# A change to a kernel

A Trainium2 kernel in Tile. Each change is traced through the code before it is run; then its result is given, and at the end why.

## The inputs

From the reference program:

~~~python
kernel_name = 'mk_adaln_d2_jaxref_r8_4d150e'
~~~

The reference program's inputs, by name, type and shape:

~~~text
L0_attn_x: float32 [4, 1024, 128]
L0_attn_qkv_w: float32 [384, 128]
L0_attn_out_w: float32 [128, 128]
L0_attn_out_b: float32 [128]
L0_ffn_router_w: float32 [8, 128]
L0_ffn_expert_w1: float32 [8, 512, 128]
L0_ffn_expert_b1: float32 [8, 512]
L0_ffn_expert_w2: float32 [8, 128, 512]
L0_ffn_expert_b2: float32 [8, 128]
L0_c: float32 [4, 128]
L0_wmod: float32 [128, 768]
L1_attn_in_proj_w: float32 [384, 128]
L1_attn_in_proj_b: float32 [384]
L1_attn_out_proj_w: float32 [128, 128]
L1_attn_out_proj_b: float32 [128]
L1_attn_Qp_w: float32 [64, 128]
L1_attn_Qp_b: float32 [64]
L1_attn_Kp_w: float32 [64, 128]
L1_attn_Kp_b: float32 [64]
L1_attn_Vp_w: float32 [128, 128]
L1_attn_Vp_b: float32 [128]
L1_attn_lam: float32 []
L1_attn_ff1_w: float32 [512, 128]
L1_attn_ff1_b: float32 [512]
L1_attn_ff2_w: float32 [128, 512]
L1_attn_ff2_b: float32 [128]
L1_attn_ln1_g: float32 [128]
L1_attn_ln1_b: float32 [128]
L1_attn_ln2_g: float32 [128]
L1_attn_ln2_b: float32 [128]
L1_ffn_Wr: float32 [128, 8]
L1_ffn_W1: float32 [8, 128, 512]
L1_ffn_b1: float32 [8, 512]
L1_ffn_W2: float32 [8, 512, 128]
L1_ffn_b2: float32 [8, 128]
L1_c: float32 [4, 128]
L1_wmod: float32 [128, 768]
~~~

## The kernel

This version passes the check below. Parts that the changes do not touch are left out, as marked.

~~~python
import math
from contextlib import ExitStack
import concourse.bass as bass
import concourse.tile as tile
from concourse import mybir
from concourse.masks import make_causal_mask, make_identity, make_upper_triangular
from concourse._compat import with_exitstack
F32 = mybir.dt.float32
AF = mybir.ActivationFunctionType
ALU = mybir.AluOpType
AX = mybir.AxisListType
PSUM = bass.MemoryType.PSUM
P = 128
B, T, C = 4, 1024, 128
NT = T // P
NH = T // 512
E, FF, NK = 8, 512, 4
H, DH, R = 16, 8, 64
G = 4
KK = int(T * 0.2)
CAP = int(T / E * 1.25)
PLACES = (384, CAP)
PARTS = (3, 2)
FAR = 65536.0
EPS = 1e-5
MASKED = -3.0e38
KEY_MIN, KEY_PAD, KEY_CHOSEN = -88.0, -1000.0, -2000.0
SEEK, AIM, DEV = 5, KK - 8, 0.8532
MID = float(T - (AIM + KK))
WIDE, STAY = 0.5, 0.85
ROWS = ["out_b", "vp_b", "ff2_b", "ln1_g", "ln1_b", "ln2_g", "ln2_b"]
@with_exitstack
def kernel_body(ctx: ExitStack, tc: tile.TileContext, a: dict, out: bass.AP):
    nc = tc.nc
    const = ctx.enter_context(tc.tile_pool(name="const", bufs=1))
    small = ctx.enter_context(tc.tile_pool(name="small", bufs=2))
    early_ctx = ExitStack()
    early = early_ctx.enter_context(tc.tile_pool(name="early", bufs=1))
    def load(name, shape, src, eng, pool=const):
        t = pool.tile(shape, F32, name=name)
        eng.dma_start(out=t, in_=src)
        return t
    x = const.tile([P, B, NT, C], F32, name="x")
# ... lines 44 to 68 left out
    o_w = const.tile([P, C], F32, name="o_w")
# ... lines 70 to 85 left out
    ident = const.tile([P, P], F32, name="ident")
    make_identity(nc, ident)
    causal = early.tile([P, P], F32, name="causal")
    make_causal_mask(nc, causal, mask_val=MASKED)
    earlier = const.tile([P, P], F32, name="earlier")
    make_upper_triangular(nc, earlier, diag=False)
    ones = const.tile([P, P], F32, name="ones")
    nc.gpsimd.memset(ones, 1.0)
    mhalf = const.tile([P, NT], F32, name="mhalf")
    nc.gpsimd.memset(mhalf, -0.5)
    halves = const.tile([P, NT], F32, name="halves")
    nc.gpsimd.memset(halves, 0.5)
    place = const.tile([P, 4, 8], F32, name="place")
# ... lines 99 to 101 left out
    for l in range(2):
        base.append(const.tile([P, E], F32, name=f"base{l}"))
        for e in range(E):
            nc.vector.memset(base[l][:, e : e + 1], float(e * PLACES[l] + 1))
    zero = early.tile([P, 256], F32, name="zero")
# ... lines 107 to 109 left out
    flags = const.tile([P, 2, B, NT], F32, name="flags")
    nc.vector.memset(flags, 0.0)
    ninth = const.tile([P, 1], F32, name="ninth")
# ... lines 113 to 116 left out
    sig = const.tile([P, 1], F32, name="sig")
# ... lines 118 to 120 left out
    osig = const.tile([P, 1], F32, name="osig")
# ... lines 122 to 124 left out
    with tc.tile_pool(name="mod", bufs=2) as mp, tc.tile_pool(
        name="mod_ps", bufs=2, space=PSUM
    ) as mps:
        for l in range(2):
            wm = mp.tile([P, 6 * C], F32, name="wm")
            nc.sync.dma_start(out=wm, in_=a[f"wmod{l}"])
            sg = mp.tile([P, B], F32, name="sg")
            nc.scalar.activation(sg, cT[l], AF.Sigmoid)
            sc = mp.tile([P, B], F32, name="sc")
            nc.vector.tensor_mul(sc, sg, cT[l])
            pc = mps.tile([P, 6, B], F32, name="pc")
# ... lines 136 to 139 left out
            cl = const.tile([P, 6, B], F32, name=f"cols{l}")
            nc.vector.tensor_copy(cl, pc)
            for k in (1, 4):
                nc.vector.tensor_scalar_add(cl[:, k, :], cl[:, k, :], 1.0)
            cols.append(cl)
            br = (const if l else early).tile([P, B, 4 if l else 2, C], F32, name=f"brow{l}")
            for b in range(B):
                scb = mp.tile([P, P], F32, name="scb")
                nc.vector.tensor_copy(scb, sc[:, b : b + 1].to_broadcast([P, P]))
                pr = mps.tile([P, 2, 512], F32, name="pr")
# ... lines 150 to 153 left out
                for slot, src in ((0, pr[:, 0, 256:384]), (1, pr[:, 1, 128:256])):
                    sgn = mp.tile([P, C], F32, name="sgn")
                    nc.vector.tensor_scalar(sgn, src, 0.0, 2.0, ALU.is_ge, ALU.mult)
                    ab = mp.tile([P, C], F32, name="ab")
# ... lines 158 to 162 left out
                if l:
                    nc.vector.tensor_copy(br[:, b, 2, :], pr[:, 0, 0:128])
                    nc.vector.tensor_scalar_add(br[:, b, 3, :], pr[:, 0, 128:256], 1.0)
            brow.append(br)
    brow0 = tc.dram_tile([P, B * 2 * C], F32, name="brow0_")
    nc.sync.dma_start(out=brow0[:], in_=brow[0].rearrange("p b s c -> p (b s c)"))
    def expert_weights(l, wpool):
        w1 = wpool.tile([P, E, FF], F32, tag="w1", name=f"w1_{l}")
        w2 = wpool.tile([P, E, NK, C], F32, tag="w2", name=f"w2_{l}")
        for e in range(E):
            if l == 0:
                nc.sync.dma_start(out=w1[:, e], in_=a["w1_0"][:, e])
                nc.sync.dma_start(out=w2[:, e], in_=a["w2_0"][:, e])
            else:
                nc.sync.dma_start(out=w1[:, e], in_=a["w1_1"][e])
                nc.sync.dma_start(
                    out=w2[:, e], in_=a["w2_1"][e].rearrange("(k p) c -> p k c", p=P)
                )
        return w1, w2
    def run(*parts):
        for part in parts:
            for _ in part:
                pass
    def normalized(dst, src, name):
        n = src.shape[1]
        st = small.tile([P, n, 6], F32, tag="ln_st", name=f"st_{name}")
        mv = small.tile([P, n, 2], F32, tag="ln_mv", name=f"mv_{name}")
# ... lines 190 to 195 left out
        ve = small.tile([P, n], F32, tag="ln_ve", name=f"ve_{name}")
        nc.vector.tensor_scalar_add(ve, mv[:, :, 1], EPS)
        rs = small.tile([P, n], F32, tag="ln_rs", name=f"rs_{name}")
# ... lines 199 to 204 left out
    free = {e: 0.0 for e in "PADG"}
    def spend(*ops, after=None):
        t = free["P"] if after is None else after
        for e, us in ops:
            if e == "-":
                t += us
            else:
                t = free[e] = max(free[e], t) + us
            t += 0.1
        return t
    class Part:
        def __init__(self, pieces, count=1, first=-1.0, last=-1.0, after=None):
            self.pieces, self.count, self.first, self.last = pieces, count, first, last
            self.after = after
            self.done, self.ready, self.wants, self.over = 0, 0.0, "", False
        def fits(self):
            t = free["P"]
            return not (
                self.over
                or self.ready > t
                or (self.after is not None and not self.after.over)
                or ("A" in self.wants and free["A"] > t + 1.35)
                or ("D" in self.wants and free["D"] > t + 1.5)
                or ("G" in self.wants and free["G"] > t + 1.0)
            )
        def go(self):
            said = next(self.pieces, None)
            if said is None:
                self.over = True
                return
            self.wants, *ops = said
            self.ready = spend(*ops)
            if "!" in self.wants:
                self.ready = 0.0
            self.done += 1
        def finish(self):
            while not self.over:
                self.go()
        def lag(self, at):
            if self.last < 0:
                return 1000.0
            return (at - self.first) / (self.last - self.first) * self.count - self.done
    def drain(parts):
        while any(not p.over for p in parts):
            now = next((p for p in parts if p.fits()), None)
            if now is None:
                free["P"] += 0.2
            else:
                now.go()
    def half(h):
        return slice(h * 512, (h + 1) * 512)
    def fours(h):
        return slice(4 * h, 4 * h + 4)
    def normal(dst, src, name):
        mv = small.tile([P, NT, 2], F32, tag=f"mv_{name[:2]}", name=f"mv_{name}")
        bn = small.tile([P, NT, 6], F32, tag=f"st_{name[:2]}", name=f"st_{name}")
# ... lines 261 to 266 left out
        rs = small.tile([P, NT], F32, tag=f"rs_{name[:2]}", name=f"rs_{name}")
# ... lines 268 to 270 left out
        nb = small.tile([P, NT], F32, tag=f"nb_{name[:2]}", name=f"nb_{name}")
        nc.vector.scalar_tensor_tensor(nb, mv[:, :, 0], -1.0, rs, ALU.mult, ALU.mult)
        for i in range(NT):
# ... lines 274 to 277 left out
            if i % 4 == 3:
                yield "A", ("D", 0.2 if i < 4 else 0.0), ("A", 1.15)
    def by_gpsimd(op, t, r):
        for h in range(NH):
            op(t[:, fours(h), :], t[:, fours(h), :], r(h))
    def rows_of(r, n=NT):
        return r.unsqueeze(1).to_broadcast([P, n, C])
    def transposed(dst, src, ps, name, scale=None, shift=None):
        for h in range(NH):
            pt = ps.tile([P, 4, P], F32, tag="ms", name=f"pt_{name}{h}")
            for k in range(4):
                nc.tensor.transpose(pt[:, k, :], src[:, 4 * h + k, :], ident)
            d = dst[:, h * 512 : (h + 1) * 512]
            s = pt.rearrange("p k t -> p (k t)")
            if scale is None:
                nc.scalar.copy(d, s)
            else:
                nc.scalar.activation(d, s, AF.Identity, bias=shift, scale=scale)
    def routed(l, b, hT, wgt, wgtT, pool, ps, places=None):
        pl = ps.tile([P, NT, E], F32, tag="ms", name=f"pl{l}{b}")
# ... lines 298 to 301 left out
        def new(tag, shape):
            return pool.tile(shape, F32, tag=tag, name=f"{tag}_{l}{b}")
        def wide(v):
            return v.unsqueeze(2).to_broadcast([P, NT, E])
# ... lines 306 to 334 left out
        if l == 0:
# ... lines 336 to 338 left out
            nc.vector.reciprocal(rd, s2)
        else:
            nc.vector.reciprocal(rd, z)
        yield "D", ("D", 1.1)
        pp = None
        if l == 1 or places is not None:
# ... lines 345 to 349 left out
            pp = ps.tile([P, NT, E], F32, tag="ms", name=f"pp{b}")
# ... lines 351 to 357 left out
        nc.vector.tensor_mul(wgt, sel_e, wide(rd))
        if places is not None:
            into, outof, both = places
            full = new("r_full", [P, NT, E])
# ... lines 362 to 387 left out
        for h in range(NH):
            pw = ps.tile([P, 4, P], F32, tag="ms", name=f"pw{l}{b}{h}")
# ... lines 390 to 395 left out
    def experts(l, w1, w2, act, run=""):
        with tc.tile_pool(name=f"ffn{l}{run}", bufs=2) as fp, tc.tile_pool(
            name=f"ffn_ps{l}{run}", bufs=2, space=PSUM
        ) as ps, tc.tile_pool(name=f"ffn_ps1{l}{run}", bufs=1, space=PSUM) as ps1:
            hTs, wgts, wgtTs = [], [], []
            for b in range(B):
                xn = fp.tile([P, NT, C], F32, tag="xn", name=f"xn{l}{b}")
                normalized(xn, x[:, b], f"f{l}{b}")
                hT = fp.tile([P, T], F32, tag="hT", bufs=B, name=f"hT{l}{b}")
# ... lines 405 to 408 left out
                wgt = fp.tile([P, NT, E], F32, tag="wgt", bufs=B, name=f"wgt{l}{b}")
                wgtT = fp.tile([E, T], F32, tag="wgtT", bufs=B, name=f"wgtT{l}{b}")
                for _ in routed(l, b, hT, wgt, wgtT, fp, ps):
                    pass
                hTs.append(hT)
                wgts.append(wgt)
                wgtTs.append(wgtT)
            def up(b, h, e):
                hid = fp.tile([P, NK, 512], F32, tag="hid", bufs=3, name=f"hid{l}{b}{h}{e}")
                for k in range(NK):
                    ph = ps.tile([P, 512], F32, tag="ph", bufs=3, name=f"ph{l}{b}{h}{e}{k}")
                    nc.tensor.matmul(
                        ph, lhsT=w1[:, e, k * P : (k + 1) * P],
                        rhs=hTs[b][:, h * 512 : (h + 1) * 512], start=True, stop=True,
                    )
                    nc.scalar.activation(
                        hid[:, k, :], ph, act, bias=b1[l][:, e * NK + k : e * NK + k + 1]
                    )
                return hid
            def down(b, h, e, hid, acc):
                py = ps.tile([P, 4, C], F32, tag="py", name=f"py{l}{b}{h}{e}")
                for i in range(4):
                    for k in range(NK):
                        nc.tensor.matmul(
                            py[:, i, :], lhsT=hid[:, k, i * P : (i + 1) * P],
                            rhs=w2[:, e, k, :], start=(k == 0), stop=(k == NK - 1),
                        )
                for i in range(4):
# ... lines 437 to 440 left out
            def begin(b, h):
                acc = fp.tile([P, 4, C], F32, tag="acc", name=f"acc{l}{b}{h}")
                pb = ps1.tile([P, 4, C], F32, tag="pb", name=f"pb{l}{b}{h}")
                for i in range(4):
                    t0 = (4 * h + i) * P
                    nc.tensor.matmul(
                        pb[:, i, :], lhsT=wgtTs[b][:, t0 : t0 + P], rhs=b2[l],
                        start=True, stop=True,
                    )
                nc.vector.tensor_copy(acc, pb)
                return acc
            def end(b, h, acc):
                xs = x[:, b, 4 * h : 4 * h + 4, :]
                nc.gpsimd.tensor_mul(acc, acc, rows_of(brow[l][:, b, 1, :], 4))
                nc.gpsimd.tensor_add(xs, xs, acc)
                if l == 1:
                    t0 = b * T + h * 512
                    nc.sync.dma_start(
                        out=out[t0 : t0 + 512].rearrange("(i p) c -> p i c", p=P), in_=xs
                    )
# ... lines 461 to 473 left out
    def empty(l):
        for b in range(B):
            n = E * PLACES[l] * C // (P * 256)
            nc.sync.dma_start(
                out=sent[l][b].rearrange("(p n r) c -> p n (r c)", p=P, n=n),
                in_=zero.unsqueeze(1).to_broadcast([P, n, 256]),
            )
    def dispatched(l, b, fp, ps):
        xn = fp.tile([P, NT, C], F32, tag="xn", name=f"xn{l}{b}")
        normalized(xn, x[:, b], f"f{l}{b}")
        yield
        hT = fp.tile([P, T], F32, tag="hTf", bufs=1, name=f"hT{l}{b}")
# ... lines 486 to 490 left out
        wgt = fp.tile([P, NT, E], F32, tag="wgt", name=f"wgt{l}{b}")
        into = fp.tile([P, NT, 2], mybir.dt.int32, tag="into", name=f"into{l}{b}")
        outof = fp.tile([P, NT, 2], mybir.dt.int32, tag="outof", bufs=3, name=f"outof{l}{b}")
        both = fp.tile([P, NT, 2], F32, tag="both", bufs=3, name=f"both{l}{b}")
# ... lines 495 to 508 left out
    def worked(l, b, w1, w2, b2r, act, fp, ps):
# ... lines 510 to 512 left out
        def up(e):
            got = fp.tile([P, m, C], F32, tag="got", bufs=3, name=f"got{l}{b}{e}")
# ... lines 515 to 518 left out
            pt = ps.tile([P, m, p], F32, tag="ms", name=f"ptg{l}{b}{e}")
            for i in range(m):
                nc.tensor.transpose(pt[:, i, :], got[:p, i, :], ident[:p, :p])
            hs = fp.tile([P, n], F32, tag="hs", name=f"hs{l}{b}{e}")
# ... lines 523 to 526 left out
            hid = fp.tile([P, NK, n], F32, tag="hid", name=f"hid{l}{b}{e}")
            for k in range(NK):
                ph = ps.tile([P, n], F32, tag="ph", name=f"ph{l}{b}{e}{k}")
# ... lines 530 to 536 left out
        def down(e):
            hid = hid_of.pop(e)
            py = ps.tile([P, m, C], F32, tag="ms", name=f"py{l}{b}{e}")
# ... lines 540 to 545 left out
            y = fp.tile([P, m, C], F32, tag="y", name=f"y{l}{b}{e}")
# ... lines 547 to 558 left out
    def gathered(l, b, fp):
        outof, both = told[l, b]
        for h in range(NH):
            acc = fp.tile([P, 4, C], F32, tag="acc", name=f"acc{l}{b}{h}")
            for i in range(4):
                ys = [fp.tile([P, C], F32, tag="ys", bufs=8, name=f"ys{l}{b}{h}{i}{k}") for k in range(2)]
# ... lines 565 to 591 left out
    def placed(l, act):
        with tc.tile_pool(name=f"w{l}", bufs=1) as wpool, tc.tile_pool(
            name=f"f{l}", bufs=2
        ) as fp, tc.tile_pool(name=f"f{l}_ps", bufs=4, space=PSUM) as ps:
            w1, w2 = expert_weights(l, wpool)
            b2r = wpool.tile([P, E, C], F32, name=f"b2r{l}")
            nc.scalar.dma_start(
                out=b2r,
                in_=a[f"b2_{l}"].rearrange("(o e) c -> o e c", o=1).to_broadcast([P, E, C]),
            )
            run(dispatched(l, 0, fp, ps))
            for b in range(B):
                if b + 1 < B:
                    run(dispatched(l, b + 1, fp, ps))
                run(worked(l, b, w1, w2, b2r, act, fp, ps))
                if b:
                    run(gathered(l, b - 1, fp))
            run(gathered(l, B - 1, fp))
    sent_by = {}
    def sent_out(b, xn, turn, fp, ps):
        yield from normal(xn, x[:, b], "f1")
        hT = turn()
        for h in range(NH):
            pt = ps.tile([P, 4, P], F32, tag="ms", name=f"ptf{b}{h}")
# ... lines 616 to 620 left out
            )
            yield "!" if h == 0 else "", ("P", 1.1), ("A", 0.7)
        wgt = fp.tile([P, NT, E], F32, tag="wgt", name=f"wgt1{b}")
        into = fp.tile([P, NT, 2], mybir.dt.int32, tag="into", name=f"into1{b}", bufs=2)
        outof = fp.tile([P, NT, 2], mybir.dt.int32, tag="outof", bufs=B, name=f"outof1{b}")
        both = fp.tile([P, NT, 2], F32, tag="both", bufs=B, name=f"both1{b}")
        yield from routed(1, b, hT, wgt, None, fp, ps, (into, outof, both))
        for i in range(NT):
            for k in range(2):
# ... lines 630 to 638 left out
                tc.add_to_no_dep_group(f"sent{b}", to.ins)
                sent_by.setdefault(b, []).append(to.ins)
            yield "", ("G", 2.1)
        told[1, b] = outof, both
    def worked_on(b, w1, w2, b2r, fp, psb, ps):
# ... lines 644 to 646 left out
        def load(e):
            gots[e] = fp.tile([P, m, C], F32, tag="got", bufs=4, name=f"got1{b}{e}")
# ... lines 649 to 652 left out
            for to in sent_by[b]:
                tc.add_manual_dep(
# ... lines 655 to 657 left out
                    ),
                    reason="a place that any of them may have filled",
                )
        def shift(e):
            pt = ps.tile([P, m, p], F32, tag="ms", name=f"ptg1{b}{e}")
            for i in range(m):
                nc.tensor.transpose(pt[:, i, :], gots[e][:p, i, :], ident[:p, :p])
            hss[e] = fp.tile([P, n], F32, tag="hs", name=f"hs1{b}{e}")
            nc.vector.tensor_scalar(
                hss[e], pt.rearrange("c m p -> c (m p)"), cols[1][:, 4, b : b + 1],
                cols[1][:, 3, b : b + 1], ALU.mult, ALU.add,
            )
        def up(e):
            ph = psb.tile([P, 2, 512], F32, tag="big", name=f"ph1{b}{e}")
            hids[e] = fp.tile([P, NK, n], F32, tag="hid", name=f"hid1{b}{e}")
            for k in range(NK):
                to = ph[:, k // 2, k % 2 * n : (k % 2 + 1) * n]
                nc.tensor.matmul(
                    to, lhsT=w1[:, e, k * P : (k + 1) * P], rhs=hss[e], start=True, stop=True
                )
            for k in range(NK):
# ... lines 679 to 682 left out
        def down(e):
            py = ps.tile([P, m, C], F32, tag="ms", name=f"py1{b}{e}")
            for i in range(m):
                for k in range(NK):
                    nc.tensor.matmul(
                        py[:p, i, :], lhsT=hids[e][:, k, i * p : (i + 1) * p],
                        rhs=w2[:, e, k, :], start=(k == 0), stop=(k == NK - 1),
                    )
            y = fp.tile([P, m, C], F32, tag="y", name=f"y1{b}{e}", bufs=3)
            nc.vector.tensor_tensor(y[:p], py[:p], rows_of(b2r[:, e, :], m)[:p], ALU.add)
            nc.sync.dma_start(
                out=done[1][b][e * n : (e + 1) * n].rearrange("(m p) c -> p m c", p=p),
# ... lines 695 to 712 left out
    def fetched(b, fp):
        outof, both = told[1, b]
        ys = {}
        for i in range(NT + 2):
            if i < NT:
                ys[i] = [fp.tile([P, C], F32, tag="ys", bufs=8, name=f"ys1{b}{i}{k}") for k in range(2)]
                for k, y in enumerate(ys[i]):
                    nc.gpsimd.indirect_dma_start(
                        out=y[:],
                        out_offset=None,
                        in_=done[1][b][:],
                        in_offset=bass.IndirectOffsetOnAxis(ap=outof[:, i, k : k + 1], axis=0),
                        bounds_check=E * CAP - 1,
                        oob_is_err=False,
                    )
                spend(("G", 2.1))
            if i >= 2:
                j = i - 2
                acc = fp.tile([P, C], F32, tag="acc", name=f"acc1{b}{j}", bufs=3)
                nc.scalar.mul(acc, ys[j][0], both[:, j, 0:1])
                nc.vector.scalar_tensor_tensor(
                    acc, ys[j][1], both[:, j, 1:2], acc, ALU.mult, ALU.add
                )
                nc.vector.tensor_tensor(acc, acc, brow[1][:, b, 1, :], ALU.mult)
                nc.vector.tensor_tensor(x[:, b, j, :], x[:, b, j, :], acc, ALU.add)
                if j % 4 == 3:
                    t0 = b * T + (j - 3) * P
                    nc.sync.dma_start(
                        out=out[t0 : t0 + 512].rearrange("(i p) c -> p i c", p=P),
                        in_=x[:, b, j - 3 : j + 1, :],
                    )
            yield "DG", ("-", 2.1), ("D", 1.0 if i >= 2 else 0.0)
    def feed_forward(end, send, psb, ps):
        with tc.tile_pool(name="w1", bufs=1) as wpool, tc.tile_pool(name="f1", bufs=2) as fp:
            w1, w2 = expert_weights(1, wpool)
            b2r = wpool.tile([P, E, C], F32, name="b2r1")
            nc.sync.dma_start(
                out=b2r,
                in_=a["b2_1"].rearrange("(o e) c -> o e c", o=1).to_broadcast([P, E, C]),
            )
            works, gets = [], []
            for b in range(B):
                works.append(
                    Part(worked_on(b, w1, w2, b2r, fp, psb, ps), after=works[-1] if b else None)
                )
                gets.append(Part(fetched(b, fp), after=works[b]))
            works[0].ready = free["P"] + 25.0
            works[B - 1].after = send
            drain([end, send, works[B - 1], gets[B - 1], *works[:-1], *gets[:-1]])
    empty(0)
    empty(1)
    with tc.tile_pool(name="a0", bufs=2) as ap, tc.tile_pool(
        name="a0_big", bufs=2, space=PSUM
    ) as psb, tc.tile_pool(name="a0_ps", bufs=2, space=PSUM) as ps:
        scale = 1.0 / math.sqrt(C)
        for b in range(B):
            xn = ap.tile([P, NT, C], F32, name="xn")
            normalized(xn, x[:, b], f"a0{b}")
            hT = ap.tile([P, T], F32, name="hT")
# ... lines 772 to 774 left out
            qT = ap.tile([P, T], F32, name="qT")
            kT = ap.tile([P, T], F32, name="kT")
            for s, dst in ((0, qT), (1, kT)):
                for h in range(NH):
                    cs = slice(h * 512, (h + 1) * 512)
                    pq = ps.tile([P, 512], F32, tag="ms", name="pq")
# ... lines 781 to 784 left out
            v = ap.tile([P, NT, C], F32, name="v")
            for h in range(NH):
                pv = ps.tile([P, 4, C], F32, tag="ms", name="pv")
# ... lines 788 to 794 left out
            def scores(qt):
                n = (qt + 1) * P
                pscr = psb.tile([P, T], F32, tag="scr", name="pscr")
# ... lines 798 to 804 left out
                nm = small.tile([P, 1], F32, name="nm0")
                nc.vector.tensor_reduce(nm, pscr[:, :n], AX.X, ALU.max, negate=True)
                nms = small.tile([P, 1], F32, name="nms0")
                nc.vector.tensor_scalar_mul(nms, nm, scale)
                pr = ap.tile([P, T], F32, name="pr")
                z = small.tile([P, 1], F32, name="z0")
# ... lines 811 to 813 left out
                rz = small.tile([P, 1], F32, name="rz0")
                nc.vector.reciprocal(rz, z)
                return qt, pr, rz
            def attend(qt, pr, rz):
                prT = ap.tile([P, NT, P], F32, name="prT")
                for k0 in range(0, qt + 1, 4):
                    k1 = min(qt + 1, k0 + 4)
                    pt = ps.tile([P, 4, P], F32, tag="tp", name="pt0")
                    for k in range(k0, k1):
                        nc.tensor.transpose(pt[:, k - k0, :], pr[:, k * P : (k + 1) * P], ident)
                    if k0:
                        nc.vector.tensor_copy(prT[:, k0:k1, :], pt[:, : k1 - k0, :])
                    else:
                        nc.scalar.copy(prT[:, k0:k1, :], pt[:, : k1 - k0, :])
                pa = ps.tile([P, P], F32, tag="ms", name="pa")
# ... lines 829 to 832 left out
                aT = ap.tile([P, P], F32, name="aT")
                nc.scalar.copy(aT, pa)
                po = ps.tile([P, C], F32, tag="ms", name="po")
                nc.tensor.matmul(po, lhsT=aT, rhs=out_w, start=True, stop=True)
                o = ap.tile([P, C], F32, name="o0")
# ... lines 838 to 841 left out
            for qt in range(NT):
                cur = scores(qt)
                if prev is not None:
                    attend(*prev)
                prev = cur
            attend(*prev)
    before = tc.dram_tile([B, P, NT * C], F32, name="before")
# ... lines 849 to 852 left out
    def attention(general):
        with tc.tile_pool(name=f"a1{general}", bufs=1) as ap, tc.tile_pool(
            name=f"a1_big{general}", bufs=2, space=PSUM
        ) as psb, tc.tile_pool(name=f"a1_ps{general}", bufs=3, space=PSUM) as ps, tc.tile_pool(
            name=f"a1_av{general}", bufs=1, space=PSUM
        ) as psa, ExitStack() as wp_ctx:
            wp = wp_ctx.enter_context(tc.tile_pool(name=f"a1w{general}", bufs=2))
            rscale = 1.0 / math.sqrt(R)
            v_first = [ap.tile([P, H, 32], F32, name=f"v_first{i}") for i in range(2)]
            v_more = [ap.tile([P, NT - 1, H, DH + 1], F32, name=f"v_more{i}") for i in range(2)]
            sVs = [ap.tile([P, NT, C + 1], F32, name=f"sV{i}") for i in range(2)]
            nmw = [ap.tile([P, 4, 4, 32], F32, name=f"nmw{i}") for i in range(2)]
# ... lines 865 to 871 left out
            def turned(dst, src):
                for h in range(NH):
                    pt = ps.tile([P, 4, P], F32, tag="ms", name="pt1")
                    for k in range(4):
                        nc.tensor.transpose(pt[:, k, :], src[:, 4 * h + k, :], ident)
                    nc.scalar.copy(dst[:, half(h)], pt.rearrange("p k t -> p (k t)"))
                    yield "!" if h == 0 else "", ("P", 1.1), ("A", 0.6)
            def project(b, g):
                while "hT" not in st[b]:
                    begins[b].go()
                hT = st[b]["hT"]
                qg = wp.tile([P, T], F32, tag="qg", name="qg")
                kg = wp.tile([P, T], F32, tag="kg", name="kg")
                for s, dst in ((0, qg), (1, kg)):
                    for h in range(NH):
                        pq = ps.tile([P, 512], F32, tag="ms", name="pqg")
                        nc.tensor.matmul(
                            pq, lhsT=in_w[:, s, g, :], rhs=hT[:, half(h)], start=True, stop=True
                        )
                        nc.scalar.activation(
                            dst[:, half(h)], pq, AF.Identity, bias=in_b[:, s, g : g + 1],
                            scale=1.0 if s else hscale,
                        )
                        yield "!", ("P", 1.05), ("A", 0.7)
                st[b]["qk", g] = qg, kg
            def begin(b):
                o = st[b] = {}
                if b >= 2:
                    ends[b - 2].finish()
                h_ = o["h_"] = ap.tile([P, NT, C], F32, tag="h_", bufs=3, name="h_")
                yield from normal(h_, x[:, b], f"a1{b}")
# ... lines 903 to 905 left out
                if b:
                    projects[b - 1, G - 1].finish()
                hT = o["hT"] = ap.tile([P, T], F32, tag="hT1", name="hT1")
                yield from turned(hT, h_)
                for h in range(NH):
                    pv = ps.tile([P, 4, C], F32, tag="ms", name="pvh")
# ... lines 912 to 918 left out
                    if h == 0:
# ... lines 920 to 925 left out
                        )
                    else:
                        nc.vector.tensor_tensor(
                            v_more[b % 2][:, 3:, :, :DH], pv,
                            vb.to_broadcast([P, 4, H, DH]), ALU.add,
                        )
                    yield "!", ("P", 1.1), ("D", 0.9)
                while b and "seen" not in st[b - 1]:
                    tops[b - 1, len(parts) - 1].go()
                sQ = o["sQ"] = ap.tile([R, T], F32, tag="sQ", name="sQ")
                sK = o["sK"] = ap.tile([R, T], F32, tag="sK", name="sK")
                for w, bias, dst in ((qp_w, qp_b, sQ), (kp_w, kp_b, sK)):
                    for h in range(NH):
                        pq = ps.tile([P, 512], F32, tag="ms", name="pq1")
# ... lines 940 to 942 left out
                for h in range(NH):
                    pv = ps.tile([P, 4, C], F32, tag="ms", name="pv1")
# ... lines 945 to 952 left out
                    yield "!", ("P", 1.1), ("D", 0.7)
                if not general:
                    if b >= 2:
                        sends[b - 2].finish()
                    yield from guessed(b)
            def guessed(b):
                o = st[b]
                hT, sQ = o["hT"], o["sQ"]
                pn = ps.tile([P, NT, R], F32, tag="ms", name="pkn")
# ... lines 962 to 966 left out
                kn = ap.tile([P, T], F32, tag="x1T", name="kn")[
# ... lines 968 to 972 left out
                pg = ps.tile([R, R + 1], F32, tag="ms", name="pg")
# ... lines 974 to 978 left out
                gram = small.tile([R, R + 1], F32, name="gram", bufs=1)
                nc.vector.tensor_scalar_mul(gram, pg, 1.0 / T)
                kb = small.tile([R, 2], F32, name="kb", bufs=1)
# ... lines 982 to 984 left out
                prod = ap.tile([P, T], F32, tag="x1T", name="prod")[:R]
                for h in range(NH):
                    pu = ps.tile([P, 512], F32, tag="ms", name="pu")
# ... lines 988 to 992 left out
                pe = ps.tile([P, NT, 3], F32, tag="ms", name="pe")
# ... lines 994 to 1001 left out
                mo = small.tile([P, NT, 3], F32, name="mo", bufs=1)
                nc.vector.tensor_copy(mo, pe)
                sd = small.tile([P, NT], F32, name="sd", bufs=1)
# ... lines 1005 to 1009 left out
                guess = o["guess"] = small.tile([P, NT, 3], F32, name="guess", bufs=2)
# ... lines 1011 to 1018 left out
            def looked_at(b, qt, ex, z):
                o = st[b]
                pk = psb.tile([P, T], F32, tag="big", name="pk")
# ... lines 1022 to 1026 left out
                nm = small.tile([P, 1], F32, name="nm1")
                nc.vector.tensor_reduce(nm, pk, AX.X, ALU.max, negate=True)
                nms = small.tile([P, 1], F32, name="nms1")
# ... lines 1030 to 1032 left out
            def row_tile(name, **kw):
                return wp.tile([P, T], F32, tag="exq", bufs=8, name=name)
            def rest_tile(name):
                return wp.tile([P, T + 8], F32, tag="lfq", name=name)
            def ended(b, qt, ex, z):
                if "sp" not in st[b]:
                    if b:
                        ends[b - 1].finish()
                    st[b]["sp"] = ap.tile([P, NT, C], F32, tag="sp", name="sp")
                exT = wp.tile([P, NT, P], F32, name="exT", bufs=1)
                for h in range(NH):
                    pt = ps.tile([P, 4, P], F32, tag="ms", name="ptk")
# ... lines 1045 to 1049 left out
                po = ps.tile([P, C + 1], F32, tag="ms", name="po1")
# ... lines 1051 to 1055 left out
                ro = small.tile([P, 1], F32, name="ro1")
# ... lines 1057 to 1061 left out
            def every(b):
                for qt in range(NT):
                    ex = row_tile("ex")
                    z = small.tile([P, 1], F32, name="z1")
                    looked_at(b, qt, ex, z)
                    if qt == NT - 1:
                        st[b]["seen"] = True
                    lf = rest_tile("lf")
                    nc.gpsimd.memset(lf[:, T:], -1.0)
                    yield "", ("P", 2.1), ("D", 1.4), ("A", 1.3)
                    for done_ in range(0, KK, 8):
                        src = lf[:, :T] if done_ else ex
                        top = small.tile([P, 8], F32, name="top")
                        nc.vector.max(top, src)
                        n = min(8, KK - done_)
                        if n == 8:
                            nc.vector.match_replace(lf[:, :T], top, src, 0.0)
                        else:
                            nc.vector.memset(top[:, n:], -1.0)
                            nc.vector.match_replace(lf, top, lf, 0.0)
                        yield "", ("D", 2.5)
                    nc.vector.tensor_tensor(ex, ex, lf[:, :T], ALU.subtract)
                    yield from ended(b, qt, ex, z)
            def looked(b, four):
                def new(name, shape, dt=F32):
                    return small.tile(shape, dt, tag=f"{name}{four}", name=name)
# ... lines 1088 to 1093 left out
                for i, ex in enumerate(exs):
                    qt = 4 * four + i
                    nms = looked_at(b, qt, ex, z[:, i : i + 1])
                    nc.scalar.activation(
                        now[:, i, 0:1], guess[:, qt, 0:1], AF.Exp, bias=nms, scale=rscale
                    )
                    yield "AD", ("P", 2.1), ("D", 1.4), ("A", 1.6)
# ... lines 1101 to 1103 left out
                for t, k, n in ((low, 1, MID - WIDE * 574.0), (high, 2, MID + WIDE * 574.0)):
                    nc.vector.tensor_tensor(
                        t[:, :, 0], now[:, :, 0], guess[:, fs, k], ALU.mult
                    )
                    nc.vector.memset(t[:, :, 1:3], n)
                for step in range(SEEK):
                    for i, ex in enumerate(exs):
                        junk = wp.tile([P, T], mybir.dt.bfloat16, name="junk", bufs=1)
                        nc.scalar.activation(
                            junk, ex, AF.Sign, bias=now[:, i, 0:1], scale=-1.0,
                            accum_out=now[:, i, 1:2],
                        )
                        yield "A!" if i < 3 else "D", ("A", 1.35)
                    nc.vector.tensor_copy(now[:, :, 2], now[:, :, 1])
                    if step:
                        nc.vector.tensor_scalar(
                            ends_[:, :, :, 2], ends_[:, :, :, 2], STAY, MID * (1.0 - STAY),
                            ALU.mult, ALU.add,
                        )
                    count = now[:, :, 1:2].to_broadcast([P, 4, 3])
                    for t, op in ((low, ALU.is_le), (high, ALU.is_gt)):
                        side_ = new("side_", [P, 4, 3], mybir.dt.int32)
                        nc.vector.tensor_scalar(side_, count, MID, None, op)
                        nc.vector.copy_predicated(t, side_, now)
                    if step < SEEK - 1:
                        yield "D", ("D", 1.0)
# ... lines 1130 to 1136 left out
                        nc.vector.tensor_tensor(rg, rg, gap[:, :, 0], ALU.mult)
                        now = new("now", [P, 4, 3])
                        nc.vector.tensor_tensor(now[:, :, 0], low[:, :, 0], rg, ALU.subtract)
                        yield "A", ("D", 0.9)
                side_ = new("side_", [P, 4, 3], mybir.dt.int32)
# ... lines 1142 to 1147 left out
                for two in range(0, 4, 2):
# ... lines 1149 to 1151 left out
                    for i in range(2):
# ... lines 1153 to 1159 left out
                        nc.vector.max(best[:, i, :], lf[:, :T])
                        lfs.append(lf)
                        yield "D", ("D", 1.21)
                    pick = new("pick", [P, 2, 8])
# ... lines 1164 to 1187 left out
                    for i in range(2):
                        ex, lf = exs[two + i], lfs[i]
                        nc.vector.match_replace(lf, top[:, i, :], lf, 0.0)
                        for h in range(NH):
                            nc.gpsimd.tensor_tensor(
                                ex[:, half(h)], ex[:, half(h)], lf[:, half(h)], ALU.subtract
                            )
                        yield "D", ("D", 1.6 if i == 0 else 1.3), ("G", 2.5)
                for i, ex in enumerate(exs):
                    yield from ended(b, 4 * four + i, ex, z[:, i : i + 1])
            urgent = []
            def need(b, g):
                if ("qk", g) not in st[b]:
                    projects[b, g].finish()
                return st[b]["qk", g]
            def shifted(b, g, h, mx):
# ... lines 1204 to 1206 left out
                pt = ps.tile([P, 4, P], F32, tag="ms", name="ptm")
# ... lines 1208 to 1211 left out
                qa = wp.tile([P, 512], F32, name="qa")
# ... lines 1213 to 1217 left out
            def maxima(b, g, h):
                if g == 0:
                    begins[b].finish()
                qg, kg = need(b, g)
                mx = small.tile([P, 4, 4, 2], F32, name="mxh")
                for q in range(4):
                    t0 = (4 * h + q) * P
                    for kh in range(2):
                        for j0 in (2, 0):
                            pm = psb.tile([P, 2, 512], F32, tag="big", name="pm")
# ... lines 1228 to 1236 left out
                            if (q, kh, j0) == (3, 1, 0):
                                shifts[b, g, h] = Part(shifted(b, g, h, mx))
                                urgent.append(shifts[b, g, h])
                            yield
            def weighed(b, g, h, k, j):
                js = slice(32 * j, 32 * j + 32)
                pw = ps.tile([P, 512], F32, tag="ms", name="pw")
                nc.tensor.matmul(
                    pw, lhsT=st[b]["qk", g][1][js, k * P : (k + 1) * P],
                    rhs=qas[b, g, h][js, :], start=True, stop=True,
                )
                nc.scalar.activation(prs[b, g, h, k][:, j, :], pw, AF.Exp)
            def values(b, g, h, k):
                if k == 0:
                    pavs[b, g, h] = psa.tile([P, 512], F32, tag="av", name="pav")
                pav = pavs[b, g, h]
                pr = prs.pop((b, g, h, k))
                for j in range(4):
                    if k:
                        v = v_more[b % 2][:, k - 1, 4 * g + j, :]
                        to = pav[32 * j : 32 * j + DH + 1, :]
                    else:
                        v = v_first[b % 2][:, 4 * g + j, :]
                        to = pav[32 * j : 32 * j + 32, :]
                    nc.tensor.matmul(
                        to, lhsT=v, rhs=pr[:, j, :], start=(k == 0), stop=(k == NT - 1)
                    )
                if k == NT - 1:
                    raw = wp.tile([P, 512], F32, name="raw")
                    nc.scalar.copy(raw, pavs.pop((b, g, h)))
                    urgent.append(Part(divided(b, g, h, raw)))
                    urgent[-1].ready = spend(("A", 0.6))
            def divided(b, g, h, raw):
                if (g, h) == (0, 0):
                    st[b]["cn"] = ap.tile([P, NT, G, 4, DH], F32, tag="cn", name="cn")
                pr = ps.tile([P, 4, P], F32, tag="ms", name="pr")
# ... lines 1273 to 1275 left out
                rden = small.tile([P, 4, 4, 1], F32, name="rden")
# ... lines 1277 to 1282 left out
            def end(b):
# ... lines 1284 to 1286 left out
                by_gpsimd(nc.gpsimd.tensor_add, h_, lambda _: rows_of(o_b, 4))
                by_gpsimd(nc.gpsimd.tensor_add, sp, lambda h: h_[:, fours(h), :])
                yield "!", ("G", 5.0)
                ctxT = ap.tile([P, T], F32, tag="x1T", name="ctxT")
                yield from turned(ctxT, cn)
                for h in range(NH):
                    pdn = ps.tile([P, 4, C], F32, tag="ms", name="pdn")
# ... lines 1294 to 1300 left out
                    nc.vector.scalar_tensor_tensor(ss, pdn, sig, ss, ALU.mult, ALU.add)
                    yield "!" if h == 0 else "D", ("P", 1.1), ("D", 0.8)
                x1 = h_
                yield from normal(x1, sp, f"l1{b}")
# ... lines 1305 to 1307 left out
                x1T = ap.tile([P, T], F32, tag="x1T", name="x1T")
                yield from turned(x1T, x1)
                by_gpsimd(nc.gpsimd.tensor_add, x1, lambda _: rows_of(row["ff2_b"], 4))
                spend(("G", 2.5))
                for q in range(4):
                    hid = ap.tile([P, NK, 256], F32, name="hid1")
                    for k0 in range(0, NK, 2):
                        ph = ps.tile([P, 2, 256], F32, tag="ms", name="ph1")
# ... lines 1316 to 1320 left out
                        for k in range(2):
# ... lines 1322 to 1324 left out
                            )
                        yield "!" if k0 == 0 else "", ("P", 1.1), ("A", 0.95)
                    pf = ps.tile([P, 2, C], F32, tag="ms", name="pf")
                    for i in range(2):
# ... lines 1329 to 1334 left out
                    nc.vector.tensor_tensor(xs, pf, xs, ALU.add)
                    yield "!" if q < 3 else "D", ("P", 1.8), ("D", 0.45)
                yield from normal(sp, x1, f"l2{b}")
                for t in (row["ln2_g"], row["ln2_b"], brow[1][:, b, 0, :]):
                    op = nc.gpsimd.tensor_add if t is row["ln2_b"] else nc.gpsimd.tensor_mul
                    by_gpsimd(op, sp, lambda _: rows_of(t, 4))
                    yield "", ("G", 2.5)
# ... lines 1342 to 1344 left out
            steps = [(*u, k) for u in units for k in range(NT)]
            per = len(steps) // B
            begins, ends, projects, tops, sends = {}, {}, {}, {}, {}
            def sends_of(b):
                def turn():
                    return ap.tile([P, T], F32, tag="x1T", name="hTf")
                yield from sent_out(b, st[b]["h_"], turn, ap, ps)
            for b in range(B):
                n = b * per
                begins[b] = Part(begin(b), 26, n - 31, n - 14)
                ends[b] = Part(end(b), 36, n + per, n + per + 30)
                sends[b] = Part(sends_of(b), 32, n + per + 30, n + per + 43, ends[b])
                for g in range(G):
                    projects[b, g] = Part(project(b, g), 4, n + 16 * g - 16, n + 16 * g - 12)
                if general:
                    parts = [Part(every(b), NT * 30, n, n + per - 1)]
                else:
                    parts = [
                        Part(looked(b, 0), 60, n, n + 42), Part(looked(b, 1), 60, n + 22, n + per - 1)
                    ]
                for f, part in enumerate(parts):
                    tops[b, f] = part
            sides = [*begins.values(), *projects.values(), *tops.values(), *ends.values()]
            if not general:
                sides += sends.values()
            qas, prs, pavs, shifts = {}, {}, {}, {}
            ahead = (x for u in units for x in maxima(*u))
            def between(n):
                for k in range(6):
                    may = [
                        p for p in urgent + sides
                        if p.first <= n and p.fits()
                    ]
                    most = max(may, key=lambda p: p.lag(n), default=None)
                    if most is None or most.lag(n) <= (0.0, 2.0, 4.0, 6.0, 8.0, 10.0)[k]:
                        return
                    most.go()
                    if most.over and most in urgent:
                        urgent.remove(most)
            def finish(parts):
                for part in list(parts):
                    part.finish()
                    if part in urgent:
                        urgent.remove(part)
            with tc.manual_schedule():
                begins[0].finish()
                for n in range(20):
                    next(ahead)
                    finish(urgent)
                last = [0.0, 0.0]
                for n, (b, g, h, k) in enumerate(steps):
                    if (b, g, h) not in qas:
                        finish([shifts[b, g, h]])
                    prs[b, g, h, k] = wp.tile([P, 4, 512], F32, name="prT")
                    for j0 in (0, 2):
                        free["P"] = max(free["P"], last[0])
                        weighed(b, g, h, k, j0)
                        weighed(b, g, h, k, j0 + 1)
                        next(ahead, None)
                        spend(("P", 1.05), ("D", 1.22))
                        last = [spend(("A", 0.6)), spend(("A", 0.6))]
                        if j0 == 0:
                            between(n)
                            if n:
                                values(*steps[n - 1])
                                spend(("P", 1.05))
                            if n % per == 0 and n:
                                for f in range(len(parts)):
                                    tops[b - 1, f].finish()
                                finish(urgent)
                        between(n)
                values(*steps[-1])
                for f in range(len(parts)):
                    tops[B - 1, f].finish()
                finish(urgent)
                wp_ctx.close()
                if general:
                    ends[B - 1].finish()
                else:
                    feed_forward(ends[B - 1], sends[B - 1], psb, ps)
    attention(0)
    again = const.tile([1, 1], mybir.dt.int32, name="again")
    with tc.tile_pool(name="fl", bufs=1) as fp, tc.tile_pool(
        name="fl_ps", bufs=1, space=PSUM
    ) as ps:
        worst = fp.tile([P, 1], F32, name="worst")
        nc.vector.tensor_reduce(worst, flags, AX.XYZ, ALU.max)
        nc.vector.tensor_scalar(worst, worst, 0.0, None, ALU.not_equal)
        pf = ps.tile([1, 1], F32, name="pfl")
        nc.tensor.matmul(pf, lhsT=worst, rhs=ones[:, 0:1], start=True, stop=True)
        nc.vector.tensor_scalar(again, pf, 0.5, None, ALU.is_gt)
    with tc.If(nc.values_load(again, min_val=0, max_val=1) > 0):
        for b in range(B):
            nc.sync.dma_start(out=x[:, b].rearrange("p i c -> p (i c)"), in_=before[b])
        with tc.tile_pool(name="w0g", bufs=1) as wpool:
            brow[0] = wpool.tile([P, B, 2, C], F32, name="brow0g")
            nc.sync.dma_start(out=brow[0].rearrange("p b s c -> p (b s c)"), in_=brow0[:])
            w1, w2 = expert_weights(0, wpool)
            experts(0, w1, w2, AF.Gelu, "g")
        attention(1)
        with tc.tile_pool(name="w1g", bufs=1) as wpool:
            w1, w2 = expert_weights(1, wpool)
            experts(1, w1, w2, AF.Relu, "g")
def _laid_out(i):
    import numpy as np
    f = {k: np.asarray(v) for k, v in i.items()}
    def heads(w):
        w = w.reshape(G, 4, DH, *w.shape[1:])
        p = np.zeros((G, 4, 32, *w.shape[3:]), w.dtype)
        p[:, :, :DH] = w
        return p.reshape(G, P, *w.shape[3:])
# ... lines 1456 to 1497 left out
def kernel(**inputs):
# ... lines 1499 to 1504 left out
    for name, v in _laid_out(inputs).items():
        arrays[f"in_{name}_dram"] = v
        args[name] = nc.dram_tensor(
            f"in_{name}_dram", v.shape, _mybir.dt.from_np(v.dtype), kind="ExternalInput"
        ).ap()
    out = nc.dram_tensor("out_0_dram", (B * T, C), F32, kind="ExternalOutput").ap()
# ... lines 1511 to 1515 left out
~~~

## The check

Each version is built for the chip and then run in the instruction-level simulator with its race detector on. The run must end, and the outputs must be finite and agree with the reference within bounds. A version can fail by a data race, a semaphore race, a deadlock, NaN or inf, wrong values, a read of memory that it has not written, or a refusal by the build. The simulator fills memory that was never written with NaN and refuses most reads of bytes that still belong to an earlier tile. Tile gives a tile its slot at its first write; tiles of one tag take their slots in the order in which the code first writes them, while other ready work may be reordered; a deadlock over slots is found when the kernel is built.

## Change 1, to the kernel above

~~~diff
--- before.py
+++ after.py
@@ -217,11 +217,11 @@
             self.pieces, self.count, self.first, self.last = pieces, count, first, last
             self.after = after
             self.done, self.ready, self.wants, self.over = 0, 0.0, "", False
-        def fits(self):
+        def fits(self, slack=0.0):
             t = free["P"]
             return not (
                 self.over
-                or self.ready > t
+                or self.ready > t + slack
                 or (self.after is not None and not self.after.over)
                 or ("A" in self.wants and free["A"] > t + 1.35)
                 or ("D" in self.wants and free["D"] > t + 1.5)
@@ -233,7 +233,7 @@
                 self.over = True
                 return
             self.wants, *ops = said
-            self.ready = spend(*ops)
+            self.ready = spend(*ops, after=self.ready)
             if "!" in self.wants:
                 self.ready = 0.0
             self.done += 1
@@ -246,7 +246,7 @@
             return (at - self.first) / (self.last - self.first) * self.count - self.done
     def drain(parts):
         while any(not p.over for p in parts):
-            now = next((p for p in parts if p.fits()), None)
+            now = next((p for p in parts if p.fits(0.5)), None)
             if now is None:
                 free["P"] += 0.2
             else:
@@ -758,7 +758,7 @@
                 gets.append(Part(fetched(b, fp), after=works[b]))
             works[0].ready = free["P"] + 25.0
             works[B - 1].after = send
-            drain([end, send, works[B - 1], gets[B - 1], *works[:-1], *gets[:-1]])
+            drain([end, send, works[B - 1], gets[B - 1], *gets[:-1], *works[:-1]])
     empty(0)
     empty(1)
     with tc.tile_pool(name="a0", bufs=2) as ap, tc.tile_pool(
@@ -1287,6 +1287,8 @@
                 by_gpsimd(nc.gpsimd.tensor_add, h_, lambda _: rows_of(o_b, 4))
                 by_gpsimd(nc.gpsimd.tensor_add, sp, lambda h: h_[:, fours(h), :])
                 yield "!", ("G", 5.0)
+                if b and not general:
+                    sends[b - 1].finish()
                 ctxT = ap.tile([P, T], F32, tag="x1T", name="ctxT")
                 yield from turned(ctxT, cn)
                 for h in range(NH):
@@ -1360,8 +1362,11 @@
                     parts = [Part(every(b), NT * 30, n, n + per - 1)]
                 else:
                     parts = [
-                        Part(looked(b, 0), 60, n, n + 42), Part(looked(b, 1), 60, n + 22, n + per - 1)
+                        Part(looked(b, 0), 60, n, n + 42),
+                        Part(looked(b, 1), 60, n + 22, n + per - 1),
                     ]
+                    if b == B - 1:
+                        parts[1].first, parts[1].last = n + 12.0, n + 56.0
                 for f, part in enumerate(parts):
                     tops[b, f] = part
             sides = [*begins.values(), *projects.values(), *tops.values(), *ends.values()]
~~~

### Trace

1. The hunks, in order.
- `fits(self, slack=0.0)`: the readiness test becomes `self.ready > t + slack`. Python bookkeeping only.
- `go`: `spend(*ops, after=self.ready)` starts a piece's estimate at the part's own `ready`. It alters `free` and `ready`, and so the order in which instructions are written.
- `drain`: `p.fits(0.5)`.
- `feed_forward`: `gets[:-1]` now rank ahead of `works[:-1]`. Tags `ys` (bufs 8), `acc` (bufs 3), `got`, `hs`, `hid`, `y`, PSUM `ms` and `big`; DRAM `done[1][b]`.
- `end(b)`: `sends[b - 1].finish()` before `ctxT`. Tag `x1T` (pool `ap`, bufs 1), `h_`, `wgt`, `into`, `outof`, `both`, PSUM `ms`.
- `parts[1].first, parts[1].last = n + 12.0, n + 56.0` for b = 3. Tags `exq` (bufs 8), `lfq` (bufs 2), `exT`, `sp`.

No tile, shape, operand, semaphore or engine instruction is added; only the written order moves.

2. `fits` and `drain`. Does the slack let a part run before its producer? The test `self.after is not None and not self.after.over` is untouched, so `works[b]`, `gets[b]` and `sends[b]` keep their chains. Does `drain` end? When nothing fits, `free["P"] += 0.2` advances until `ready` and the A, D, G tests clear. The chains are `send` after `end`, `works[3]` after `send`, `works[1]` after `works[0]`, `works[2]` after `works[1]`, `gets[b]` after `works[b]`. They hold no cycle, so the loop terminates.

3. `go`. Before, `t` began at `free["P"]`; now it begins at `self.ready`. Example with `free["P"] = 100`, `free["D"] = 90`, `ready = 0`, op `("D", 1.0)`: old `free["D"] = 101`, new `free["D"] = 91`, `ready = 91.1`, and the part fits again at once. For ops that begin with P, `max(free["P"], t)` gives the old value whenever `ready <= free["P"]`. In `finish()`, `ready` may lie ahead, so the estimates run later. Parts therefore interleave differently everywhere, `attention(1)` included. Semaphores come from Tile, so the question is whether any new written order breaks a data or slot dependency.

4. Data guards in attention. `project` has `while "hT" not in st[b]: begins[b].go()`; `need` finishes `projects[b, g]`; `maxima` finishes `begins[b]` at `g == 0`; `begin` finishes `ends[b - 2]`, `projects[b - 1, G - 1]` and `sends[b - 2]`; `ended` finishes `ends[b - 1]` before it takes `sp`. None of these reads `free` or `ready`. With `per` = 4 × 2 × 8 = 64, `ends[b].first = n + 64`. At that step `between(n)` at `j0 == 0` runs before `values(*steps[n - 1])`, so the first piece of `end(b)` could be written before `cn` is complete. That piece adds into `h_` and `sp` and yields; `cn` is read in the second piece. A second piece in the same `between` needs `lag > 2`, and `lag` is (0/30) × 36 − done ≤ 0, so not even the first piece goes. After `values`, `finish(urgent)` writes the last `divided`. Lines 1284 to 1286 are left out.

5. Tag `x1T`, one slot, used by `kn`, `prod`, `ctxT`, `x1T` and `hTf`. A deadlock arises if a new tile is first written while the earlier one still has a reader written later on the same in-order queue. For b = 1: `sends[0]` takes `hTf` through `turn()` and reads it in `routed`, two yields later. `ends[1].first` = 128; `sends[0]` spans 94 to 107. The new line makes `sends[0]` complete before `ctxT` is written, whatever the timing. Is the call re-entrant? It runs inside `ends[b]`, and `sends[b - 1]` calls no other part in the printed lines. Does it bypass `after = ends[b - 1]`? `end(b)` uses `sp` of batch b, and `ended` finished `ends[b - 1]` before creating it, so `after` is already met. `sends` is filled before any generator runs.

6. `guessed(b)` against the same tag. `begins[2]` spans 97 to 114, and calls `ends[0].finish()` and `sends[0].finish()` before `kn`. The next user is `end(1)` at 128 or later. It can be forced early only by `ended(2, ...)`, which starts at 128 or later, or by `begin(3)` from step 161. `begin(1)` spans 33 to 50 and is finished by `maxima(1, 0, ...)`, 20 pieces ahead, before `ends[0]` at 64. The order for b = 3 is `kn`, `prod` (by 178), then `ctxT` of `end(2)` at 192. `sends[2]` spans 222 to 235; if it lags, `end(3)` in `drain` finishes it before `ctxT`, and `works[2]` reads `sent_by[2]` only after two whole `works`, with `end` ranked first.

7. `looked(3, 1)` from step 204 instead of 214, n = 192. `exq` has 8 slots and each `looked` holds 4 `exs`, so both parts of batch 3 fit together: 8 of 8. Batch 2's tiles are released because `tops[2, f].finish()` is written at step 192. The small tiles that `new` makes carry `tag=f"{name}{four}"`, separate per part. A shared risk is `lfq` with 2 slots: a part writes `lf` 0, yields, writes `lf` 1, yields, and reads both later. If part 1 wrote an `lf` on VectorE between those, it would wait on a later VectorE read. Pieces before the `lf` stage: 4, then 4 × 6 + 5 = 29, about 33. It lasts about 14 pieces. Part 0 paces 60/42 per step: pieces 33 to 47 fall at steps n + 23 to n + 33. Part 1 paces 60/44: piece 33 at n + 12 + 24 = n + 36. The margin is about 3 steps, or about 5 pieces of lag, down from about 12 steps. `between` picks the largest lag, and the new `spend` makes D-only pieces fit sooner, so part 0 is favoured when behind. Lines 1149 to 1187 are partly left out. No printed line forbids the overlap; the pacing keeps it away.

8. `sp` for batch 3: `ended` creates it at first use from either part, after `ends[2].finish()`. Each `qt` is its own call, so for `sp` the order between parts is free.

9. The `drain` order. `gets[b]` starts after `works[b]` is over, so every store to `done[1][b]` is written first. `ys` has 8 slots. One `fetched` holds tiles i − 2, i − 1, i at trip i, and 4 tiles across a yield. Two interleaved hold 4 + 4, and a new pair makes 10. Would that block? Among `gets[0..2]`, `gets[b]` now outranks `works[b + 1]`, and it has 10 pieces of about 3 µs against eight experts of work, so it is mostly over before `gets[b + 1]` may start. `gets[3]` can overlap another, since `works[3]` ranks higher. In an overlap, the ninth and tenth tile wait for a release: at trip i of one part the pair waits on `ys[i - 2]` of the other or its own. Its own pair i − 2 is read right after the gathers, on ScalarE and VectorE, which do not queue behind the GpSimd DMA unless they read it; they read only `ys[j]`. Those reads free two slots, so the wait resolves. `acc` is written and consumed within one piece.

10. Weighing. No certain fault was found. The possible ones are slot deadlocks found at build: `lfq` shared by the two `looked(3, ·)` parts first, then three `fetched` parts or two `worked_on` parts interleaving under the new estimates. The riskiest moved access is the write of `ctxT` into the single `x1T` slot, closed by `sends[b - 1].finish()`. The forecast is a pass.

Verdict before the run: it passes the check (chance of passing: 77 in 100).

### Result

The version deadlocked.

~~~text
DeadlockException: Deadlock detected!
Tile hid130_16971 (needed by I-16976, InstActivation from kernel.py::679) is waiting for a slot of tag 'hid' of pool 'f1' (bufs=2); all of that tag's slots are held by hid125_16910, hid126_16943.
If the tiles on a line above must be live at the same time, raise bufs= for their tag or give some of them another tag.
  line 1516, in kernel: with _tile.TileContext(nc) as tc:
~~~

## Trying a fix

The Activation of line 679, in `up`, writes `hid130` (batch 3, expert 0) while `hid125` and `hid126` (batch 2, experts 5 and 6) hold both slots of `hid`, so `works[3]` started inside `works[2]`. `works[B - 1].after = send` replaces the link to `works[2]`, and `drain` ranks `works[3]` first. Once `send` ends, it may overtake. The `down` calls that free those slots are then written later. The moved `*gets[:-1]` and the new estimates likely left `works[2]` unfinished at that moment. Step 10 only listed such interleaving as possible. This repair makes `works[3]` wait for both parts. More `hid` slots would leave `got`, `hs` and `y` shared. The same slip lets two `fetched` parts want ten `ys` of eight, so they are chained too.

~~~diff
--- before.py
+++ after.py
@@ -216,5 +216,5 @@
         def __init__(self, pieces, count=1, first=-1.0, last=-1.0, after=None):
             self.pieces, self.count, self.first, self.last = pieces, count, first, last
-            self.after = after
+            self.after = [after] if after else []
             self.done, self.ready, self.wants, self.over = 0, 0.0, "", False
         def fits(self, slack=0.0):
@@ -223,5 +223,5 @@
                 self.over
                 or self.ready > t + slack
-                or (self.after is not None and not self.after.over)
+                or any(not p.over for p in self.after)
                 or ("A" in self.wants and free["A"] > t + 1.35)
                 or ("D" in self.wants and free["D"] > t + 1.5)
@@ -757,6 +757,8 @@
                 )
                 gets.append(Part(fetched(b, fp), after=works[b]))
+                if b:
+                    gets[b].after.append(gets[b - 1])
             works[0].ready = free["P"] + 25.0
-            works[B - 1].after = send
+            works[B - 1].after.append(send)
             drain([end, send, works[B - 1], gets[B - 1], *gets[:-1], *works[:-1]])
     empty(0)
~~~

`works[3]` now starts only when `works[2]` and `send` are over, so at most one `worked_on` holds `hid`, `hs`, `got` and `y`. One `fetched` needs at most six `ys` of eight. The waits form no cycle, so `drain` still ends. No space is added. The remaining risk is a second slot fault that the first one hid, likely in `ms` between `end`, `send` and a work, or in the rescheduled `attention(1)`. A pass is likely. Chance of passing: 82 in 100.

The patched version passed the check.

The run bears out the added waits; no run tested the `gets` chain alone, and the patched version was not run on a chip. The patch cures the fault for the check, giving up `works[3]` before `works[2]` ends and `fetched` parts side by side. `drain([end, send, works[B - 1]` ranks `works[3]` third, not first. That `down` is written later rests on left-out lines. The `fetched` parts had no link to one another that was overwritten: each `gets[b]` waited only for `works[b]`. Step 7's `lfq` pair still rests on pacing.

## Why change 1 failed

The rule comes from the message: a tile gets a slot only when one of the `bufs` slots of its tag is free, and the release must not wait behind the work that needs it. The cycle is not printed. The overwriting line also stands in the kernel before the change, where the written order that the old ranking and estimates gave did not deadlock. The change reordered the ranking and the estimates; which edit suffices was not run.

On a chip. The build stops while the instructions are being ordered, so no program exists and nothing reaches a chip.

The trace in hindsight. Step 2 listed "`works[3]` after `send`" and tested the chains only for cycles; it missed that the assignment drops the link to `works[2]`. Step 9 saw that "`works[3]` ranks higher" but counted only `ys` and `acc`. `hid`, named in step 1, was never counted, though the code shows no `bufs=` on it, a pool with `bufs=2`, and `hids[e]` kept from `up` to `down`. Step 10 ranked "two `worked_on` parts interleaving" last, untested, and its "riskiest moved access", the write of `ctxT`, is not the one that the message names.

By the printed yields step 7's "4 × 6 + 5 = 29" is 28, since the last `SEEK` step has four; the fifth is in the lines left out.

Step 9's "the wait resolves" for overlapping `fetched` parts is not run; the patched version removes that overlap with `gets[b].after.append(gets[b - 1])`. It keeps the shared `lfq` of step 7 and builds.

To carry over. When a change alters the ranking or time estimates that interleave generator parts, list every pair of parts that no chain of `after` links separates, watching for assignments that overwrite a link. For each tag such a pair shares, add the tiles held across yields and those that the next piece writes, and compare with `bufs`. A larger sum is a risk; it is a deadlock when the release that is needed waits behind the write that needs it.
